# A change to a kernel

A Trainium2 kernel in raw Bass. Each change is traced through the code before it is run; then its result is given, and at the end why.

## The kernel

This version passes the check below.

~~~python
from contextlib import ExitStack
import math
import numpy as np
import concourse.bass as bass
from concourse import mybir
F32 = mybir.dt.float32
F32R = mybir.dt.float32r
BF16 = mybir.dt.bfloat16
I32 = mybir.dt.int32
ALU = mybir.AluOpType
ACT = mybir.ActivationFunctionType
P = 128
B, C, L = 128, 32, 512
N = 64
I = 1376
HB = 4
NBLK = C // HB
TOK = HB * B
LB = L // P
CH = -(-I // P)
TAIL = I - (CH - 1) * P
PAIRS = (CH + 1) // 2
KA, KB = 16, 32
ANGLE, DECAY, SIN, SIN_HALF = 13, 14, 3, 7
M = KB + KA
JC = C // 2
FIRST = 2
LEN0, UNIT, STEPS = M + 1, M + 1 + 4, M + 1 + 4 + KA
CONSTS = STEPS + M
PADK = P - 1
ROW = 640
K_GROUPS = [slice(0, FIRST), slice(FIRST, 6), slice(6, JC)]
WARM = (5, 14)
EARLY, MIDDLE = 2 * P, 5 * P
READ = 1
EMPTY = 2
UP20 = 2.0 ** 20
DOWN20 = 2.0 ** -20
FLOOR = 1.5 * 2.0 ** -6
TOP = 448.0 * 2.0 ** -20
MAGIC = 1.5 * 2.0 ** 23
LOG2E = 1.4426950408889634
LN2_HI = 0.693145751953125
LN2_LO = 0.6931471805599453 - LN2_HI
INV_2PI = 1.0 / (2 * math.pi)
TURN = 6.283185
PI2_1 = 6.28125
PI2_2 = 2 * math.pi - PI2_1
PI_IN = 3.1415925
def width(c):
    return P if c < CH - 1 else TAIL
def pair_rows(e):
    return (P, 2) if e < PAIRS - 1 else (TAIL, 1)
def adaln_ffn_kernel(nc, xT, xn, params, scales, wg_d, wu_d, wd_d, out):
    kpad = nc.dram_tensor("kpad_scratch", (C, ROW), F32, kind="Internal")
    toep_d = bass.AP(kpad, 0, [[HB * ROW, NBLK], [1, P], [ROW, HB], [1, L]])
    with ExitStack() as ctx:
        def sb(name, shape, dt=F32):
            return ctx.enter_context(nc.sbuf_tensor(name, shape, dt))
        def sem(name):
            return ctx.enter_context(nc.semaphore(name))
        def bank(name):
            return ctx.enter_context(nc.psum_tensor(name, [P, 512], F32))
        gate_ps = [bank(f"gate_ps{i}") for i in range(2)]
        up_ps = [bank(f"up_ps{i}") for i in range(2)]
        down_ps = [bank(f"down_ps{i}") for i in range(2)]
        y_ps = [bank(f"y_ps{i}") for i in range(2)]
        wg = sb("wg", [P, LB, I], BF16)
        wu = sb("wu", [P, LB, I], BF16)
        wd = sb("wd", [P, CH, L], BF16)
        prm = sb("prm", [P, 6 * JC + CONSTS])
        sl = sb("sl", [P, 6 + B])
        dsk, cst = prm[:, 5 * JC:6 * JC], prm[:, 6 * JC:]
        scl, leni = sl[:, 0:6], sl[:, 6:].bitcast(I32)
        lenf = sb("lenf", [P, B])
        mask = sb("mask", [P, LB, B])
        fac = sb("fac", [P, 10])
        R_GATE, R_UP, S_GATE, S_UP, S_DOWN, R_DOWN, T_UP, D_GATE, D_UP = range(9)
        sm = sb("sm", [P, 40, JC])
        zrow = sb("zrow", [C, P])
        toep = [sb(f"toep{i}", [P, HB, L]) for i in range(2)]
        xt = [sb(f"xt{i}", [P, HB, L]) for i in range(2)]
        res = [sb(f"res{i}", [P, HB, L]) for i in range(2)]
        ym = [sb(f"ym{i}", [P, L]) for i in range(2)]
        yv = [sb(f"yv{i}", [P, 2, L]) for i in range(2)]
        yc = [sb(f"yc{i}", [P, 2, L]) for i in range(2)]
        yt = [sb(f"yt{i}", [P, 2, L]) for i in range(2)]
        yq = [sb(f"yq{i}", [P, 2, LB, TOK], BF16) for i in range(2)]
        sil = [sb(f"sil{i}", [P, TOK]) for i in range(2)]
        hv = [sb(f"hv{i}", [P, 2, TOK]) for i in range(2)]
        hc = [sb(f"hc{i}", [P, 2, TOK]) for i in range(2)]
        ht = [sb(f"ht{i}", [P, 2, TOK]) for i in range(2)]
        hq = [sb(f"hq{i}", [P, CH, TOK], BF16) for i in range(2)]
        def inside(tile, lo, *shape):
            flat = tile[:].rearrange("p a b -> p (a b)")
            flat = flat if flat.dtype == F32 else flat.bitcast(F32)
            flat = flat[:, lo:lo + math.prod(shape)]
            if len(shape) == 3:
                return flat.rearrange("p (j t m) -> p j t m", t=shape[1], m=shape[2])
            return flat.rearrange("p (j m) -> p j m", m=shape[1])
        turns, whole = inside(res[0], 0, JC, M), inside(res[0], JC * M, JC, M)
        wave = inside(res[1], 0, JC, 2, M)
        dec = inside(hq[0], 0, JC, M)
        gu, gv = inside(hq[1], 0, JC, 2, KA), inside(hq[1], 2 * JC * KA, JC, 2, KA)
        gk = inside(hq[1], 4 * JC * KA, JC, 2, KA)
        krow = inside(hq[1], 6 * JC * KA, C, KB)[0:KA]
        halves = [slice(0, N), slice(N, P)]
        params_in, scales_in = sem("params_in"), sem("scales_in")
        gate_in, up_in = sem("gate_in"), sem("up_in")
        middle_in, weights_in, down_in = sem("middle_in"), sem("weights_in"), sem("down_in")
        xt_in = [sem(f"xt_in{i}") for i in range(2)]
        conv_in = [sem(f"conv_in{i}") for i in range(2)]
        copied = [sem(f"copied{i}") for i in range(2)]
        added = [sem(f"added{i}") for i in range(2)]
        xlast_in = sem("xlast_in")
        chain = sem("chain")
        zeros_set, zeros_in, k_stored = sem("zeros_set"), sem("zeros_in"), [sem(f"k_stored{i}") for i in range(len(K_GROUPS))]
        toep_head = sem("toep_head")
        toep_first = [sem(f"toep_first{h}") for h in range(HB)]
        decay_ready, dec_ready = sem("decay_ready"), sem("dec_ready")
        angle_ready, sines_ready = sem("angle_ready"), sem("sines_ready")
        turns_ready, abs_turns_ready, wave_ready = sem("turns_ready"), sem("abs_turns_ready"), sem("wave_ready")
        g_ready, scales_ready, fac_ready = sem("g_ready"), sem("scales_ready"), sem("fac_ready")
        k_ready, k_copied = sem("k_ready"), sem("k_copied")
        gate_ready, up_ready, silu_done = sem("gate_ready"), sem("up_ready"), sem("silu_done")
        prod_done, abs_ready = sem("prod_done"), sem("abs_ready")
        t_done, hr_done, hq_ready = sem("t_done"), sem("hr_done"), sem("hq_ready")
        y_ready, ym_done, yscaled = sem("y_ready"), sem("ym_done"), sem("yscaled")
        yt_done, yr_done, yq_ready = sem("yt_done"), sem("yr_done"), sem("yq_ready")
        down_ready, out_done, last_done = sem("down_ready"), sem("out_done"), sem("last_done")
        stored = sem("stored")
        def at_least(eng, s, v):
            if not (isinstance(v, int) and v <= 0):
                eng.wait_ge(s, v)
        def k_in_bank(i, half):
            js = K_GROUPS[i]
            bank, lo = (down_ps, gate_ps, down_ps)[i][half], (0, 0, 2 * KB)[i]
            return bank[0:KA, lo:lo + (js.stop - js.start) * KB].rearrange("p (j b) -> p j b", b=KB)
        def rows_of_k(i, half):
            return krow[:].rearrange("p (j f) b -> p j f b", f=2)[:, K_GROUPS[i], half]
        def last_bank(t, cols):
            return gate_ps[0] if cols.start else (y_ps[0], y_ps[1], down_ps[0], down_ps[1])[t]
        block = ctx.enter_context(nc.Block())
        @block.sync
        def _(sp):
            sp.dma_start(prm[:], params).then_inc(params_in, 16)
            sp.dma_start(sl[:], scales).then_inc(scales_in, 16)
            sp.wait_ge(zeros_set, 1)
            sp.dma_start(bass.AP(kpad, 0, [[ROW, C], [1, PADK]]), zrow[:, 0:PADK]).then_inc(zeros_in, 16)
            def load_x_t(g, par):
                sp.dma_start(xt[par][:], xT[g]).then_inc(xt_in[par], 16)
            def load_toep(g, par):
                sp.dma_start(toep[par][:], toep_d[g]).then_inc(conv_in[par], 16)
            def copy_x(g, par):
                sp.dma_start(out[:, bass.ts(g, HB), :], xn[:, bass.ts(g, HB), :]).then_inc(copied[par], 16)
            load_x_t(0, 0)
            load_x_t(1, 1)
            def store_k(b):
                lo, n = 2 * K_GROUPS[b].start, 2 * (K_GROUPS[b].stop - K_GROUPS[b].start)
                sp.wait_ge(k_copied, 2 * (b + 1))
                sp.dma_start(bass.AP(kpad, lo * ROW + PADK, [[KB, KA], [ROW, n], [1, KB]]),
                             krow[:, lo:lo + n, :]).then_inc(k_stored[b], 16)
            store_k(0)
            sp.wait_ge(zeros_in, 16)
            sp.wait_ge(k_stored[0], 16)
            sp.dma_start(toep[0][:, 0, 0:P], toep_d[0, :, 0, 0:P]).then_inc(toep_head, 16)
            sp.dma_start(toep[0][:, 0, P:], toep_d[0, :, 0, P:]).then_inc(toep_first[0], 16)
            for h in range(1, HB):
                sp.dma_start(toep[0][:, h], toep_d[0, :, h]).then_inc(toep_first[h], 16)
            store_k(1)
            sp.wait_ge(k_stored[1], 16)
            load_toep(1, 1)
            store_k(2)
            def next_conv(g, par):
                at_least(sp, y_ready, HB * (g - 1))
                load_x_t(g, par)
                load_toep(g, par)
            sp.wait_ge(y_ready, HB)
            load_x_t(2, 0)
            sp.wait_ge(k_stored[2], 16)
            load_toep(2, 0)
            copy_x(0, 0)
            next_conv(3, 1)
            copy_x(1, 1)
            with sp.Fori(0, (NBLK - 4) // 2) as j:
                for par in range(2):
                    at_least(sp, added[par], 16 * (j + 1))
                    copy_x(2 * j + 2 + par, par)
                    next_conv(2 * j + 4 + par, par)
            sp.wait_ge(added[0], 16 * (NBLK // 2 - 1))
            copy_x(NBLK - 2, 0)
            sp.wait_ge(y_ready, HB * (NBLK - 1))
            sp.dma_start(xt[0][:], xn[:, HB * (NBLK - 1):HB * NBLK, :]).then_inc(xlast_in, 16)
            for t, part, cols in LAST_PARTS:
                sp.wait_ge(last_done, t + part + 1)
                sp.dma_start(out[:, HB * (NBLK - 1) + t, cols], xt[0][:, t, cols]).then_inc(stored, 16)
            sp.wait_ge(stored, 16 * len(LAST_PARTS))
        @block.gpsimd
        def _(pool):
            nc.gpsimd.memset(zrow[:], 0.0).then_inc(zeros_set, 1)
            pool.wait_ge(zeros_in, 16)
            pool.wait_ge(scales_in, 16)
            pool.dma_start(wg[:, :, 0:EARLY], wg_d[:, :, 0:EARLY]).then_inc(gate_in, 16)
            pool.dma_start(wu[:, :, 0:EARLY], wu_d[:, :, 0:EARLY]).then_inc(up_in, 16)
            pool.wait_ge(toep_first[HB - 1], 16)
            pool.dma_start(wg[:, :, EARLY:MIDDLE], wg_d[:, :, EARLY:MIDDLE]).then_inc(middle_in, 16)
            pool.dma_start(wu[:, :, EARLY:MIDDLE], wu_d[:, :, EARLY:MIDDLE]).then_inc(middle_in, 16)
            pool.dma_start(wg[:, :, MIDDLE:], wg_d[:, :, MIDDLE:]).then_inc(weights_in, 16)
            pool.dma_start(wu[:, :, MIDDLE:], wu_d[:, :, MIDDLE:]).then_inc(weights_in, 16)
            pool.wait_ge(conv_in[1], 16)
            pool.dma_start(wd[:, 0:CH - 1, :],
                           wd_d[0:(CH - 1) * P, :].rearrange("(k p) n -> p k n", p=P)).then_inc(down_in, 16)
            pool.dma_start(wd[0:TAIL, CH - 1, :], wd_d[(CH - 1) * P:I, :]).then_inc(down_in, 16)
            def add_to_x(g, par, half):
                at_least(pool, out_done, EMPTY + HB * (g + 1))
                at_least(pool, copied[par], 16 * (half + 1))
                pool.dma_start(out[:, bass.ts(g, HB), :], res[par][:], accum_op=ALU.add).then_inc(added[par], 16)
            add_to_x(0, 0, 0)
            with pool.Fori(0, (NBLK - 4) // 2) as j:
                add_to_x(2 * j + 1, 1, j)
                add_to_x(2 * j + 2, 0, j + 1)
            add_to_x(NBLK - 3, 1, (NBLK - 3) // 2)
            add_to_x(NBLK - 2, 0, (NBLK - 2) // 2)
            pool.wait_ge(added[0], 16 * (NBLK // 2))
            pool.wait_ge(added[1], 16 * (NBLK // 2 - 1))
        @block.scalar
        def _(act):
            def decays(i):
                js = K_GROUPS[i]
                for j in range(js.start, js.stop):
                    last = nc.scalar.activation(dec[:, j], cst[:, 0:M], ACT.Exp, scale=sm[:, DECAY, j:j + 1])
                last.then_inc(dec_ready, 1)
            act.wait_ge(params_in, 16)
            act.wait_ge(decay_ready, 1)
            decays(0)
            act.wait_ge(angle_ready, 1)
            nc.scalar.activation(sm[:, SIN, :], sm[:, ANGLE, :], ACT.Sin)
            nc.scalar.activation(sm[:, SIN_HALF, :], sm[:, ANGLE, :], ACT.Sin, scale=0.5).then_inc(sines_ready, 1)
            def waves(i):
                js = K_GROUPS[i]
                act.wait_ge(turns_ready, i + 1)
                nc.scalar.activation(whole[:, js], turns[:, js], ACT.Abs).then_inc(abs_turns_ready, 1)
                nc.scalar.activation(wave[:, js, 1], turns[:, js], ACT.Sin, scale=-TURN)
                act.wait_ge(abs_turns_ready, i + 1)
                nc.scalar.activation(wave[:, js, 0], whole[:, js], ACT.Sin, bias=cst[:, M:M + 1],
                                     scale=-TURN).then_inc(wave_ready, 1)
            def copy_k(i):
                for half in range(2):
                    act.wait_ge(k_ready, 2 * i + half + 1)
                    nc.scalar.copy(rows_of_k(i, half), k_in_bank(i, half)).then_inc(k_copied, 1)
            waves(0)
            decays(1)
            decays(2)
            copy_k(0)
            act.wait_ge(fac_ready, 1)
            nc.scalar.activation(sil[0][:, 0:1], fac[:, 0:1], ACT.Silu)
            waves(1)
            waves(2)
            copy_k(1)
            def scale_y(g, h):
                m = HB * g + h
                q = h % 2
                at_least(act, ym_done, m + 1)
                at_least(act, yt_done, m - 1)
                nc.scalar.activation(yv[q][:, 0, :], ym[q][:], ACT.Copy, scale=fac[:, D_GATE:D_GATE + 1])
                nc.scalar.activation(yv[q][:, 1, :], ym[q][:], ACT.Copy, scale=fac[:, D_UP:D_UP + 1])
            def magnitude_y(g, h):
                m = HB * g + h
                q = h % 2
                at_least(act, yr_done, m - 1)
                nc.scalar.activation(yc[q][:, 0, :], ym[q][:], ACT.Abs, scale=fac[:, R_GATE:R_GATE + 1])
                nc.scalar.activation(yc[q][:, 1, :], ym[q][:], ACT.Abs,
                                     scale=fac[:, R_UP:R_UP + 1]).then_inc(yscaled, 1)
            def abs_prod(m, e, n):
                w, k = pair_rows(e)
                at_least(act, prod_done, n)
                at_least(act, hr_done, m - 1)
                nc.scalar.activation(hc[e % 2][0:w, 0:k], hv[e % 2][0:w, 0:k], ACT.Abs, scale=UP20).then_inc(abs_ready, 1)
            def down_scaled(g, par, half, t):
                if t == 0:
                    at_least(act, copied[par], 16 * (half + 1))
                at_least(act, down_ready, READ + HB * g + t + 1)
                nc.scalar.activation(res[par][:, t, :], down_ps[t % 2][:], ACT.Copy,
                                     scale=fac[:, S_DOWN:S_DOWN + 1]).then_inc(out_done, 1)
            def slots(g, par, half, first, ahead):
                for c in range(CH):
                    n = CH * g + c
                    b = (par + c) % 2
                    w = width(c)
                    at_least(act, gate_ready, n + 1)
                    at_least(act, prod_done, n - 1)
                    nc.scalar.activation(sil[b][0:w, :], gate_ps[b][0:w, :], ACT.Silu,
                                         scale=fac[0:w, S_GATE:S_GATE + 1]).then_inc(silu_done, 1)
                    if c and c % 2 == 0:
                        abs_prod(PAIRS * g + c // 2 - 1, c // 2 - 1, n)
                    elif c == 0 and not first:
                        abs_prod(PAIRS * g - 1, PAIRS - 1, n)
                    if ahead and c in MAGNITUDE_PLAN and not (first and MAGNITUDE_PLAN[c][1] == 0):
                        magnitude_y(g + 1, MAGNITUDE_PLAN[c][1])
                    if ahead and c in SCALE_PLAN and not (first and SCALE_PLAN[c][1] == 0):
                        scale_y(g + 1, SCALE_PLAN[c][1])
                    if c in OUT_SLOTS and not first:
                        down_scaled(g - 1, 1 - par, half, OUT_SLOTS.index(c))
            act.wait_ge(scales_ready, 1)
            for h in range(HB):
                if h:
                    scale_y(0, h)
                else:
                    act.wait_ge(ym_done, 1)
                magnitude_y(0, h)
            copy_k(2)
            scale_y(1, 0)
            magnitude_y(1, 0)
            slots(0, 0, None, True, 2)
            with act.Fori(0, (NBLK - 4) // 2) as j:
                slots(2 * j + 1, 1, j, False, 2)
                slots(2 * j + 2, 0, j, False, 2)
            slots(NBLK - 3, 1, NBLK // 2 - 2, False, 2)
            slots(NBLK - 2, 0, NBLK // 2 - 2, False, 1)
            slots(NBLK - 1, 1, NBLK // 2 - 1, False, 0)
            abs_prod(PAIRS * NBLK - 1, PAIRS - 1, CH * NBLK)
        @block.tensor
        def _(pe):
            pe.wait_ge(params_in, 16)
            def k_of(i):
                js = K_GROUPS[i]
                pe.wait_ge(g_ready, i + 1)
                for j in range(js.start, js.stop):
                    for t in range(2):
                        for half, rows in enumerate(halves):
                            nc.tensor.matmul(k_in_bank(i, half)[:, j - js.start], gk[rows, j, t],
                                             wave[rows, j, t, 0:KB], start=(j == js.start and t == 0), stop=False)
                for half in range(2):
                    row = slice(N * half, N * half + 1)
                    nc.tensor.matmul(k_in_bank(i, half)[:, :, 0], cst[row, UNIT:UNIT + KA], dsk[row, js],
                                     start=False, stop=True).then_inc(k_ready, 1)
            def warm(count):
                for n in range(count):
                    nc.tensor.matmul(y_ps[n % 2][:], wg[:, 0, 0:P], wg[:, 0:2, 0:EARLY], start=True, stop=True)
            pe.wait_ge(angle_ready, 1)
            for n in range(WARM[0]):
                nc.tensor.matmul(y_ps[n % 2][:, 0:6 * JC + CONSTS], prm[:, 0:P], prm[:], start=True, stop=True)
            k_of(0)
            pe.wait_ge(gate_in, 16)
            warm(WARM[1])
            k_of(1)
            def conv(g, par, half, h, distances):
                m = HB * g + h
                if distances[0] == 0:
                    if isinstance(m, int) and m < HB:
                        pe.wait_ge(toep_first[h] if h else toep_head, 16)
                    elif h == 0:
                        at_least(pe, conv_in[par], 16 * (half + par))
                    if h == 0:
                        at_least(pe, xt_in[par], 16 * (half + 1))
                    at_least(pe, ym_done, m - 1)
                for d in distances:
                    if d == 1 and isinstance(m, int) and m == 0:
                        pe.wait_ge(toep_first[0], 16)
                    last = nc.tensor.matmul(y_ps[h % 2][:, d * P:L], toep[par][:, h, d * P:(d + 1) * P],
                                            xt[par][:, h, 0:L - d * P], start=(d == 0), stop=(d == 2))
                if d == 2:
                    last.then_inc(y_ready, 1)
            def down_part(g, par, c):
                for s in range(HB * c, HB * (c + 1)):
                    t, k = divmod(s, CH)
                    w = width(k)
                    if t == 0:
                        at_least(pe, hq_ready, PAIRS * g + k // 2 + 1)
                    if k == 0:
                        at_least(pe, out_done, EMPTY + HB * g + t - 1)
                    mm = nc.tensor.matmul(down_ps[t % 2][:], hq[par][0:w, k, t * P:(t + 1) * P],
                                          wd[0:w, k, :], start=(k == 0), stop=(k == CH - 1))
                    if k == CH - 1:
                        mm.then_inc(down_ready, 1)
            def by_channel(h):
                pe.wait_ge(yq_ready, h + 1)
                cols = slice(h * B, (h + 1) * B)
                for c in range(2):
                    for ps, wt, version, ready in ((gate_ps, wg, 0, gate_ready), (up_ps, wu, 1, up_ready)):
                        for k in range(LB):
                            mm = nc.tensor.matmul(ps[c][:, cols], wt[:, k, c * P:(c + 1) * P],
                                                  yq[0][:, version, k, cols], start=(k == 0), stop=(k == LB - 1))
                        if h == HB - 1:
                            mm.then_inc(ready, 1)
            def slots(g, par, half, down, ahead):
                for c in range(CH):
                    n = CH * g + c
                    b = (par + c) % 2
                    w = width(c)
                    if not (isinstance(n, int) and n < 2):
                        if c * P == MIDDLE and not down:
                            pe.wait_ge(weights_in, 32)
                        at_least(pe, silu_done, n - 1)
                        at_least(pe, prod_done, n - 1)
                        for lo, hi in (((0, HB - 1), (HB - 1, HB)) if c == 0 else ((0, HB),)):
                            if c == 0:
                                at_least(pe, yq_ready, HB * g + hi)
                            cols = slice(lo * B, hi * B)
                            for ps, wt, version, ready in ((gate_ps, wg, 0, gate_ready), (up_ps, wu, 1, up_ready)):
                                for k in range(LB):
                                    mm = nc.tensor.matmul(ps[b][0:w, cols], wt[:, k, c * P:c * P + w],
                                                          yq[par][:, version, k, cols], start=(k == 0), stop=(k == LB - 1))
                                if hi == HB:
                                    mm.then_inc(ready, 1)
                    for step, h, distances in CONV_PLAN.get(c, ()):
                        if step <= ahead and (down or (step, h) != (1, 1)):
                            conv(g + step, (par + step) % 2, half + (1 if step == 2 else par), h, distances)
                    if down:
                        down_part(g - 1, 1 - par, c)
            for h in range(HB):
                conv(0, 0, 0, h, [0, 1, 3, 2])
            k_of(2)
            pe.wait_ge(k_copied, 4)
            pe.wait_ge(up_in, 16)
            by_channel(0)
            conv(1, 1, 0, 0, [0, 1, 3, 2])
            by_channel(1)
            conv(1, 1, 0, 1, [0, 1, 3, 2])
            by_channel(2)
            by_channel(3)
            pe.wait_ge(middle_in, 32)
            slots(0, 0, 0, False, 2)
            pe.wait_ge(k_copied, 2 * len(K_GROUPS))
            pe.wait_ge(down_in, 32)
            with pe.Fori(0, (NBLK - 4) // 2) as j:
                slots(2 * j + 1, 1, j, True, 2)
                slots(2 * j + 2, 0, j + 1, True, 2)
            slots(NBLK - 3, 1, (NBLK - 3) // 2, True, 2)
            slots(NBLK - 2, 0, (NBLK - 2) // 2, True, 1)
            slots(NBLK - 1, 1, None, True, 0)
            full = slice(0, L)
            for t, chunks, cols in ((0, range(6), full), (1, range(6), full), (0, range(6, 8), full), (1, range(6, 8), full),
                                    (2, range(6), full), (0, range(8, CH), full), (1, range(8, CH), full),
                                    (2, range(6, CH), full), (3, range(CH), slice(0, L // 2)),
                                    (3, range(CH), slice(L // 2, L))):
                for k in chunks:
                    w = width(k)
                    if t == 0:
                        pe.wait_ge(hq_ready, PAIRS * (NBLK - 1) + k // 2 + 1)
                    if t >= 2 and k == 0:
                        pe.wait_ge(out_done, EMPTY + HB * (NBLK - 1) + t - 3)
                    mm = nc.tensor.matmul(last_bank(t, cols)[:, cols], hq[1][0:w, k, t * P:(t + 1) * P],
                                          wd[0:w, k, cols], start=(k == 0), stop=(k == CH - 1))
                    if k == CH - 1:
                        mm.then_inc(down_ready, 1)
        @block.vector
        def _(dve):
            v = nc.vector
            done = [0]
            def did(ins):
                done[0] += 1
                ins.then_inc(chain, 1)
                return done[0]
            def after(tag):
                dve.wait_ge(chain, tag)
            def link(ins):
                after(did(ins))
            def s(i, n=1):
                return sm[:, i:i + n, :]
            def f(i):
                return fac[:, i:i + 1]
            def sc(i):
                return scl[:, i:i + 1]
            v.memset(fac[:], 0.0).then_inc(out_done, EMPTY)
            dve.wait_ge(params_in, 16)
            pr = prm[:, 0:5 * JC].rearrange("p (f h) -> p f h", f=5)
            ai, cc = pr[:, 2:3, :], pr[:, 3:5, :]
            dt, ar, decay = s(8), s(9), s(DECAY)
            thetas, kt, r = s(15, 3), s(0, 3), s(10, 3)
            x, kx, rx, qx, two_x, less = s(19), s(20), s(21), s(22), s(23), s(24)
            expm1, expx, norm, half = s(25), s(26), s(27), s(28)
            c_ai, c_ar, g = s(29, 2), s(31, 2), s(33, 2)
            gre, gim = s(33), s(34)
            sr, si, g_sr, g_si = s(35), s(36), s(29, 2), s(31, 2)
            def both(ap):
                return ap.broadcast_to([P, 2, JC])
            ex, ek, er, eq, two_k = pr[:, 0:2, :], s(0, 2), s(2, 2), s(4, 2), s(6, 2)
            e = did(v.tensor_scalar(ex, ex, -87.0, 88.0, ALU.max, ALU.min))
            v.tensor_tensor(c_ai, cc, both(ai), ALU.mult)
            after(e)
            e = did(v.tensor_scalar(ek, ex, LOG2E, MAGIC, ALU.mult, ALU.add))
            v.scalar_tensor_tensor(half, ai, 0.5, ai, ALU.mult, ALU.mult)
            after(e)
            e = did(v.tensor_scalar(ek, ek, MAGIC, None, ALU.subtract))
            after(e)
            e = did(v.scalar_tensor_tensor(er, ek, -LN2_HI, ex, ALU.mult, ALU.add))
            after(e)
            e = did(v.scalar_tensor_tensor(er, ek, -LN2_LO, er, ALU.mult, ALU.add))
            v.tensor_scalar(two_k.bitcast(I32), ek, 127.0, 2.0 ** 23, ALU.add, ALU.mult)
            after(e)
            e = did(v.tensor_scalar(eq, er, 1.0 / math.factorial(7), None, ALU.mult))
            dve.wait_ge(scales_in, 16)
            v.reciprocal(f(R_GATE), sc(0))
            after(e)
            e = did(v.scalar_tensor_tensor(eq, eq, 1.0 / math.factorial(6), er, ALU.add, ALU.mult))
            v.reciprocal(f(R_UP), sc(1))
            after(e)
            e = did(v.scalar_tensor_tensor(eq, eq, 1.0 / math.factorial(5), er, ALU.add, ALU.mult))
            v.reciprocal(f(R_DOWN), sc(2)).then_inc(down_ready, READ)
            after(e)
            e = did(v.scalar_tensor_tensor(eq, eq, 1.0 / math.factorial(4), er, ALU.add, ALU.mult))
            v.scalar_tensor_tensor(f(S_GATE), sc(0), UP20, sc(3), ALU.mult, ALU.mult)
            after(e)
            e = did(v.scalar_tensor_tensor(eq, eq, 1.0 / math.factorial(3), er, ALU.add, ALU.mult))
            v.tensor_tensor(f(T_UP), sc(1), sc(4), ALU.mult)
            after(e)
            e = did(v.scalar_tensor_tensor(eq, eq, 1.0 / math.factorial(2), er, ALU.add, ALU.mult))
            v.scalar_tensor_tensor(f(S_DOWN), sc(2), UP20, sc(5), ALU.mult, ALU.mult)
            after(e)
            e = did(v.scalar_tensor_tensor(eq, eq, 1.0, er, ALU.add, ALU.mult))
            v.tensor_tensor(f(S_UP), f(T_UP), f(R_DOWN), ALU.mult)
            v.tensor_scalar(f(D_GATE), f(R_GATE), DOWN20, None, ALU.mult)
            after(e)
            e = did(v.scalar_tensor_tensor(s(8, 2), eq, 1.0, two_k, ALU.add, ALU.mult))
            v.tensor_scalar(f(D_UP), f(R_UP), DOWN20, None, ALU.mult).then_inc(fac_ready, 1)
            after(e)
            v.scalar_tensor_tensor(decay, ar, -1.0, dt, ALU.mult, ALU.mult).then_inc(decay_ready, 1)
            a = did(v.tensor_tensor(s(15), ai, dt, ALU.mult))
            v.tensor_tensor(s(16), ai, dt, ALU.mult)
            after(a)
            a = did(v.tensor_scalar(s(17), s(15), float(KB), None, ALU.mult))
            dve.wait_ge(decay_ready, 1)
            b = did(v.tensor_scalar(x, decay, -87.0, None, ALU.max))
            def in_steps(ap):
                return ap.rearrange("p j (t m) -> p j t m", m=KA)
            def tau_by_j(js):
                return r[:, :, js].rearrange("p t (j o) -> p j t o", o=1).broadcast_to([P, js.stop - js.start, 3, KA])
            def steps(js):
                table = cst[:, STEPS:CONSTS].rearrange("p (o t m) -> p o t m", o=1, m=KA)
                return table.broadcast_to([P, js.stop - js.start, 3, KA])
            after(a)
            a = did(v.tensor_scalar(kt, thetas, INV_2PI, MAGIC, ALU.mult, ALU.add))
            after(b)
            b = did(v.tensor_scalar(kx, x, LOG2E, MAGIC, ALU.mult, ALU.add))
            after(a)
            a = did(v.tensor_scalar(kt, kt, MAGIC, None, ALU.subtract))
            after(b)
            b = did(v.tensor_scalar(kx, kx, MAGIC, None, ALU.subtract))
            after(a)
            a = did(v.scalar_tensor_tensor(r, kt, -PI2_1, thetas, ALU.mult, ALU.add))
            after(b)
            b = did(v.scalar_tensor_tensor(rx, kx, -LN2_HI, x, ALU.mult, ALU.add))
            after(a)
            a = did(v.scalar_tensor_tensor(r, kt, -PI2_2, r, ALU.mult, ALU.add))
            after(b)
            b = did(v.scalar_tensor_tensor(rx, kx, -LN2_LO, rx, ALU.mult, ALU.add))
            after(a)
            v.tensor_scalar(s(ANGLE), s(10), PI_IN, -PI_IN, ALU.min, ALU.max).then_inc(angle_ready, 1)
            js = K_GROUPS[0]
            a = did(v.tensor_tensor(in_steps(turns[:, js]), tau_by_j(js), steps(js), ALU.mult))
            after(b)
            b = did(v.tensor_scalar(qx, rx, 1.0 / math.factorial(7), None, ALU.mult))
            after(a)
            a = did(v.tensor_scalar(whole[:, js], turns[:, js], MAGIC, MAGIC, ALU.add, ALU.subtract))
            after(b)
            b = did(v.scalar_tensor_tensor(qx, qx, 1.0 / math.factorial(6), rx, ALU.add, ALU.mult))
            after(a)
            v.tensor_tensor(turns[:, js], turns[:, js], whole[:, js], ALU.subtract).then_inc(turns_ready, 1)
            after(b)
            b = did(v.scalar_tensor_tensor(qx, qx, 1.0 / math.factorial(5), rx, ALU.add, ALU.mult))
            c = did(v.scalar_tensor_tensor(norm, ar, 0.5, ar, ALU.mult, ALU.mult))
            after(b)
            b = did(v.scalar_tensor_tensor(qx, qx, 1.0 / math.factorial(4), rx, ALU.add, ALU.mult))
            v.tensor_tensor(c_ar, cc, both(ar), ALU.mult)
            after(b)
            b = did(v.scalar_tensor_tensor(qx, qx, 1.0 / math.factorial(3), rx, ALU.add, ALU.mult))
            c = did(v.tensor_tensor(norm, norm, half, ALU.add))
            after(b)
            b = did(v.scalar_tensor_tensor(qx, qx, 1.0 / math.factorial(2), rx, ALU.add, ALU.mult))
            v.tensor_scalar(two_x.bitcast(I32), kx, 127.0, 2.0 ** 23, ALU.add, ALU.mult)
            after(b)
            b = did(v.scalar_tensor_tensor(qx, qx, 1.0, rx, ALU.add, ALU.mult))
            c = did(v.reciprocal(norm, norm))
            after(b)
            b = did(v.tensor_tensor(qx, qx, two_x, ALU.mult))
            v.tensor_scalar(less, two_x, -1.0, None, ALU.add)
            v.tensor_tensor(gre, s(30), s(31), ALU.subtract)
            c = did(v.tensor_tensor(gim, s(29), s(32), ALU.add))
            after(c)
            b = did(v.tensor_tensor(expm1, qx, less, ALU.add))
            dve.wait_ge(sines_ready, 1)
            a = did(v.scalar_tensor_tensor(sr, s(SIN_HALF), -2.0, s(SIN_HALF), ALU.mult, ALU.mult))
            after(b)
            b = did(v.tensor_scalar(expx, expm1, 1.0, None, ALU.add))
            c = did(v.tensor_tensor(g, g, both(norm), ALU.mult))
            after(b)
            a = did(v.tensor_tensor(sr, sr, expx, ALU.mult))
            b = did(v.tensor_tensor(si, s(SIN), expx, ALU.mult))
            after(a)
            a = did(v.tensor_tensor(sr, sr, expm1, ALU.add))
            after(b)
            b = did(v.tensor_tensor(g_si, g, both(si), ALU.mult))
            after(a)
            a = did(v.tensor_tensor(g_sr, g, both(sr), ALU.mult))
            after(a)
            v.tensor_tensor(s(38), s(29), s(32), ALU.add)
            a = did(v.tensor_tensor(s(39), s(31), s(30), ALU.subtract))
            def pair_by_j(ap, js, m):
                n = js.stop - js.start
                return ap[:, :, js].rearrange("p (o t) j -> p j t o", t=1).broadcast_to([P, n, 2, m])
            def g_of(i):
                js = K_GROUPS[i]
                n = js.stop - js.start
                dve.wait_ge(wave_ready, i + 1)
                dve.wait_ge(dec_ready, i + 1)
                after(a)
                w = did(v.tensor_tensor(wave[:, js], wave[:, js],
                                        dec[:, js].rearrange("p j (t m) -> p j t m", t=1).broadcast_to([P, n, 2, M]),
                                        ALU.mult))
                after(w)
                v.tensor_tensor(gu[:, js], wave[:, js, :, KB:], pair_by_j(s(38), js, KA), ALU.mult)
                w = did(v.tensor_tensor(gv[:, js], wave[:, js, :, KB:], pair_by_j(s(39), js, KA), ALU.mult))
                after(w)
                v.tensor_tensor(gk[:, js, 0], gu[:, js, 0], gv[:, js, 1], ALU.add)
                v.tensor_tensor(gk[:, js, 1], gv[:, js, 0], gu[:, js, 1], ALU.subtract).then_inc(g_ready, 1)
            g_of(0)
            js = K_GROUPS[1]
            w = did(v.tensor_tensor(in_steps(turns[:, js]), tau_by_j(js), steps(js), ALU.mult))
            last = did(v.tensor_copy(lenf[:], leni))
            after(w)
            w = did(v.tensor_scalar(whole[:, js], turns[:, js], MAGIC, MAGIC, ALU.add, ALU.subtract))
            after(last)
            v.tensor_scalar(mask[:, 0, :], lenf[:], cst[:, LEN0:LEN0 + 1], None, ALU.is_gt)
            after(w)
            v.tensor_tensor(turns[:, js], turns[:, js], whole[:, js], ALU.subtract).then_inc(turns_ready, 1)
            js = K_GROUPS[2]
            w = did(v.tensor_tensor(in_steps(turns[:, js]), tau_by_j(js), steps(js), ALU.mult))
            v.tensor_scalar(mask[:, 1, :], lenf[:], cst[:, LEN0 + 1:LEN0 + 2], None, ALU.is_gt)
            after(w)
            w = did(v.tensor_scalar(whole[:, js], turns[:, js], MAGIC, MAGIC, ALU.add, ALU.subtract))
            v.tensor_scalar(mask[:, 2, :], lenf[:], cst[:, LEN0 + 2:LEN0 + 3], None, ALU.is_gt)
            after(w)
            v.tensor_tensor(turns[:, js], turns[:, js], whole[:, js], ALU.subtract).then_inc(turns_ready, 1)
            v.tensor_scalar(mask[:, 3, :], lenf[:], cst[:, LEN0 + 3:LEN0 + 4], None, ALU.is_gt).then_inc(scales_ready, 1)
            g_of(1)
            g_of(2)
            dve.wait_ge(scales_ready, 1)
            def mask_y(g, h):
                m = HB * g + h
                q = h % 2
                at_least(dve, y_ready, m + 1)
                at_least(dve, yscaled, m - 1)
                v.tensor_tensor(ym[q][:], y_ps[q][:], mask[:].rearrange("p k b -> p (k b)"),
                                ALU.mult).then_inc(ym_done, 1)
            def sum_y(g, h):
                m = HB * g + h
                q = h % 2
                at_least(dve, yscaled, m + 1)
                v.scalar_tensor_tensor(yt[q][:], yc[q][:], FLOOR, yv[q][:], ALU.max, ALU.add).then_inc(yt_done, 1)
            def yq_of(par, h):
                return yq[par][:, :, :, h * B:(h + 1) * B].rearrange("p v k b -> p (v k) b")
            def round_y(g, par, h):
                m = HB * g + h
                q = h % 2
                at_least(dve, yt_done, m + 1)
                at_least(dve, up_ready, CH * (g - 1))
                v.scalar_tensor_tensor(yq_of(par, h), yc[q][:].rearrange("p v (k b) -> p (v k) b", k=LB), FLOOR,
                                       yt[q][:].rearrange("p v (k b) -> p (v k) b", k=LB), ALU.max, ALU.subtract,
                                       reverse1=True).then_inc(yr_done, 1)
            def clip_y(g, par, h):
                at_least(dve, yr_done, HB * g + h + 1)
                v.tensor_scalar(yq_of(par, h), yq_of(par, h), TOP, -TOP, ALU.min, ALU.max).then_inc(yq_ready, 1)
            def product(n, m, par, c):
                b, w = (par + c) % 2, width(c)
                at_least(dve, silu_done, n + 1)
                at_least(dve, up_ready, n + 1)
                if c % 2 == 0:
                    at_least(dve, t_done, m - 1)
                v.scalar_tensor_tensor(hv[c // 2 % 2][0:w, c % 2], up_ps[b][0:w, :], fac[0:w, S_UP:S_UP + 1],
                                       sil[b][0:w, :], ALU.mult, ALU.mult).then_inc(prod_done, 1)
            def rounded_sum(m, e):
                w, k = pair_rows(e)
                at_least(dve, abs_ready, m + 1)
                at_least(dve, hr_done, m - 1)
                v.scalar_tensor_tensor(ht[e % 2][0:w, 0:k], hc[e % 2][0:w, 0:k], FLOOR, hv[e % 2][0:w, 0:k],
                                       ALU.max, ALU.add).then_inc(t_done, 1)
            def rounded(m, g, par, e):
                w, k = pair_rows(e)
                at_least(dve, t_done, m + 1)
                if e == 0:
                    at_least(dve, down_ready, READ + HB * (g - 1))
                v.scalar_tensor_tensor(hq[par][0:w, 2 * e:2 * e + k, :], hc[e % 2][0:w, 0:k], FLOOR,
                                       ht[e % 2][0:w, 0:k], ALU.max, ALU.subtract, reverse1=True).then_inc(hr_done, 1)
            def clip(m, par, e):
                w, k = pair_rows(e)
                at_least(dve, hr_done, m + 1)
                part = hq[par][0:w, 2 * e:2 * e + k, :]
                v.tensor_scalar(part, part, TOP, -TOP, ALU.min, ALU.max).then_inc(hq_ready, 1)
            def residual(t, ps, part, cols):
                if t == 0:
                    dve.wait_ge(xlast_in, 16)
                dve.wait_ge(down_ready, READ + HB * (NBLK - 1) + t + part + 1)
                v.scalar_tensor_tensor(xt[0][:, t, cols], ps[:, cols], f(S_DOWN), xt[0][:, t, cols],
                                       ALU.mult, ALU.add).then_inc(last_done, 1)
            def slots(g, par, first, ahead):
                for c in range(CH):
                    n = CH * g + c
                    m = PAIRS * g + c // 2
                    product(n, m, par, c)
                    if c % 2 == 0 and c:
                        rounded_sum(m - 1, c // 2 - 1)
                    if c == 0 and not first:
                        rounded_sum(m - 1, PAIRS - 1)
                        rounded(m - 2, g - 1, 1 - par, PAIRS - 2)
                    if c == 1 and not first:
                        rounded(m - 1, g - 1, 1 - par, PAIRS - 1)
                    if first and c == 0:
                        sum_y(1, 0)
                    elif first and c == 1:
                        round_y(1, 1, 0)
                        clip_y(1, 1, 0)
                    elif c in MASK_PLAN and MASK_PLAN[c][0] <= ahead:
                        mask_y(g + MASK_PLAN[c][0], MASK_PLAN[c][1])
                    if c == 1 and not first:
                        clip(m - 2, 1 - par, PAIRS - 2)
                        clip(m - 1, 1 - par, PAIRS - 1)
                    if c % 2 and c > 1:
                        rounded(m - 1, g, par, c // 2 - 1)
                    if ahead and c in SUM_PLAN and not (first and SUM_PLAN[c] == 0):
                        sum_y(g + 1, SUM_PLAN[c])
                    if c >= 4 and c % 2 == 0:
                        clip(m - 2, par, c // 2 - 2)
                    if ahead and c in ROUND_PLAN and not (first and ROUND_PLAN[c] == 0):
                        round_y(g + 1, 1 - par, ROUND_PLAN[c])
                    if ahead and c in CLIP_PLAN and not (first and CLIP_PLAN[c] == 0):
                        clip_y(g + 1, 1 - par, CLIP_PLAN[c])
            mask_y(0, 0)
            dve.wait_ge(ym_done, 1)
            v.tensor_scalar(yv[0][:, 0, :], ym[0][:], f(D_GATE), None, ALU.mult)
            link(v.tensor_scalar(yv[0][:, 1, :], ym[0][:], f(D_UP), None, ALU.mult))
            mask_y(0, 1)
            sum_y(0, 0)
            round_y(0, 0, 0)
            mask_y(0, 2)
            clip_y(0, 0, 0)
            sum_y(0, 1)
            round_y(0, 0, 1)
            mask_y(0, 3)
            clip_y(0, 0, 1)
            sum_y(0, 2)
            round_y(0, 0, 2)
            clip_y(0, 0, 2)
            sum_y(0, 3)
            mask_y(1, 0)
            round_y(0, 0, 3)
            clip_y(0, 0, 3)
            mask_y(1, 1)
            dve.wait_ge(k_ready, 2 * len(K_GROUPS))
            slots(0, 0, True, 2)
            for stored_k in k_stored:
                dve.wait_ge(stored_k, 16)
            with dve.Fori(0, (NBLK - 4) // 2) as j:
                slots(2 * j + 1, 1, False, 2)
                slots(2 * j + 2, 0, False, 2)
            slots(NBLK - 3, 1, False, 2)
            slots(NBLK - 2, 0, False, 1)
            slots(NBLK - 1, 1, False, 0)
            last = PAIRS * NBLK - 1
            rounded(last - 1, NBLK - 1, 1, PAIRS - 2)
            rounded_sum(last, PAIRS - 1)
            clip(last - 1, 1, PAIRS - 2)
            rounded(last, NBLK - 1, 1, PAIRS - 1)
            clip(last, 1, PAIRS - 1)
            for t, part, cols in LAST_PARTS:
                residual(t, last_bank(t, cols), part, cols)
CONV_PLAN = {
    7: [(2, 0, [0])], 8: [(2, 0, [1, 3])], 9: [(2, 0, [2]), (2, 1, [0])], 10: [(2, 1, [1, 3])],
    0: [(1, 1, [2])], 1: [(1, 2, [0])], 2: [(1, 2, [1, 3])], 3: [(1, 2, [2]), (1, 3, [0])],
    4: [(1, 3, [1, 3])], 5: [(1, 3, [2])],
}
MASK_PLAN = {9: (2, 0), 0: (1, 1), 3: (1, 2), 5: (1, 3)}
SCALE_PLAN = {0: (1, 0), 1: (1, 1), 4: (1, 2), 6: (1, 3)}
MAGNITUDE_PLAN = {1: (1, 0), 2: (1, 1), 5: (1, 2), 7: (1, 3)}
SUM_PLAN = {2: 0, 3: 1, 6: 2, 8: 3}
ROUND_PLAN = {3: 0, 4: 1, 7: 2, 9: 3}
CLIP_PLAN = {3: 0, 4: 1, 7: 2, 9: 3}
OUT_SLOTS = [3, 6, 9, 10]
LAST_PARTS = [(0, 0, slice(0, L)), (1, 0, slice(0, L)), (2, 0, slice(0, L)),
              (HB - 1, 0, slice(0, L // 2)), (HB - 1, 1, slice(L // 2, L))]
def trig_constants():
    t = np.zeros((P, CONSTS), np.float32)
    t[:, 0:KB] = np.arange(KB)
    t[:, KB:M] = KB * np.arange(KA)
    t[:, M] = math.pi / 2
    t[:, LEN0:UNIT] = np.arange(P)[:, None] + P * np.arange(LB)[None, :]
    t[:, STEPS:] = np.concatenate([np.arange(KB), np.arange(KA)]) / (2 * math.pi)
    t[0, UNIT] = t[N, UNIT] = 1.0
    return t
def kernel(**inputs):
    import concourse.bacc as bacc
    from concourse.bass_utils import run_bass_kernel_spmd
    a = {k: np.asarray(v) for k, v in inputs.items()}
    x = a["x"]
    xt = x.transpose(1, 2, 0).reshape(NBLK, HB, LB, P, B)[:, :, :, ::-1, :]
    xt = xt.transpose(0, 3, 1, 2, 4).reshape(NBLK, P, HB, L)
    def by_channel(z):
        return z.reshape(JC, 2, N).transpose(1, 2, 0).reshape(P, JC)
    log_dt = np.broadcast_to(a["L0_cond_log_dt"][:, None], (C, N))
    params = np.concatenate([by_channel(z) for z in (
        log_dt, a["L0_cond_log_A_real"], a["L0_cond_A_imag"], a["L0_cond_C"][..., 0], a["L0_cond_C"][..., 1],
        np.broadcast_to(a["L0_cond_D"][:, None], (C, N)))] + [trig_constants()], axis=1)
    scales = np.stack([a[f"L0_ffn_{n}"].reshape(()) for n in
                       ("gate_in_scale", "up_in_scale", "down_in_scale", "gate_w_scale", "up_w_scale", "down_w_scale")])
    lengths = a["itok_B_78_3631"].astype(np.int32).view(np.float32)
    scales = np.broadcast_to(np.concatenate([scales.astype(np.float32), lengths])[None, :], (P, 6 + B))
    def by_k(w):
        return w.T.reshape(LB, P, I).transpose(1, 0, 2)
    arrays = {
        "in_xT": xt, "in_x": x, "in_params": params, "in_scales": scales,
        "in_gate": by_k(a["L0_ffn_gate_w"]), "in_up": by_k(a["L0_ffn_up_w"]), "in_down": a["L0_ffn_down_w"].T,
    }
    nc = bacc.Bacc("TRN2", target_bir_lowering=False, num_devices=1)
    arrays = {k: np.ascontiguousarray(z) for k, z in arrays.items()}
    args = [nc.dram_tensor(k, z.shape, mybir.dt.from_np(z.dtype), kind="ExternalInput").ap() for k, z in arrays.items()]
    args.append(nc.dram_tensor("out", (B, C, L), F32, kind="ExternalOutput").ap())
    adaln_ffn_kernel(nc, *args)
    r = run_bass_kernel_spmd(nc, [arrays], core_ids=[0])
    return r.results[0]["out"]
~~~

## The check

Each version is built for the chip and then run in the instruction-level simulator with its race detector on. The run must end, and the outputs must be finite and agree with the reference within bounds. A version can fail by a data race, a semaphore race, a deadlock, NaN or inf, wrong values, a read of memory that it has not written, or a refusal by the build. The simulator fills memory that was never written with NaN and refuses most reads of bytes that still belong to an earlier tile.

## Change 1, to the kernel above

~~~diff
--- before.py
+++ after.py
@@ -21,6 +21,7 @@
 TAIL = I - (CH - 1) * P
 PAIRS = (CH + 1) // 2
 KA, KB = 16, 32
+AHEAD = 12
 ANGLE, DECAY, SIN, SIN_HALF = 13, 14, 3, 7
 M = KB + KA
 JC = C // 2
@@ -154,7 +155,6 @@
             def copy_x(g, par):
                 sp.dma_start(out[:, bass.ts(g, HB), :], xn[:, bass.ts(g, HB), :]).then_inc(copied[par], 16)
             load_x_t(0, 0)
-            load_x_t(1, 1)
             def store_k(b):
                 lo, n = 2 * K_GROUPS[b].start, 2 * (K_GROUPS[b].stop - K_GROUPS[b].start)
                 sp.wait_ge(k_copied, 2 * (b + 1))
@@ -167,6 +167,7 @@
             sp.dma_start(toep[0][:, 0, P:], toep_d[0, :, 0, P:]).then_inc(toep_first[0], 16)
             for h in range(1, HB):
                 sp.dma_start(toep[0][:, h], toep_d[0, :, h]).then_inc(toep_first[h], 16)
+            load_x_t(1, 1)
             store_k(1)
             sp.wait_ge(k_stored[1], 16)
             load_toep(1, 1)
@@ -202,9 +203,9 @@
             pool.wait_ge(scales_in, 16)
             pool.dma_start(wg[:, :, 0:EARLY], wg_d[:, :, 0:EARLY]).then_inc(gate_in, 16)
             pool.dma_start(wu[:, :, 0:EARLY], wu_d[:, :, 0:EARLY]).then_inc(up_in, 16)
-            pool.wait_ge(toep_first[HB - 1], 16)
             pool.dma_start(wg[:, :, EARLY:MIDDLE], wg_d[:, :, EARLY:MIDDLE]).then_inc(middle_in, 16)
             pool.dma_start(wu[:, :, EARLY:MIDDLE], wu_d[:, :, EARLY:MIDDLE]).then_inc(middle_in, 16)
+            pool.wait_ge(toep_first[HB - 1], 16)
             pool.dma_start(wg[:, :, MIDDLE:], wg_d[:, :, MIDDLE:]).then_inc(weights_in, 16)
             pool.dma_start(wu[:, :, MIDDLE:], wu_d[:, :, MIDDLE:]).then_inc(weights_in, 16)
             pool.wait_ge(conv_in[1], 16)
@@ -225,14 +226,15 @@
             pool.wait_ge(added[1], 16 * (NBLK // 2 - 1))
         @block.scalar
         def _(act):
-            def decays(i):
-                js = K_GROUPS[i]
+            def decays(js):
                 for j in range(js.start, js.stop):
                     last = nc.scalar.activation(dec[:, j], cst[:, 0:M], ACT.Exp, scale=sm[:, DECAY, j:j + 1])
                 last.then_inc(dec_ready, 1)
+            act.wait_ge(out_done, EMPTY)
+            nc.scalar.activation(sil[0][:, 0:1], fac[:, 0:1], ACT.Exp)
             act.wait_ge(params_in, 16)
             act.wait_ge(decay_ready, 1)
-            decays(0)
+            decays(K_GROUPS[0])
             act.wait_ge(angle_ready, 1)
             nc.scalar.activation(sm[:, SIN, :], sm[:, ANGLE, :], ACT.Sin)
             nc.scalar.activation(sm[:, SIN_HALF, :], sm[:, ANGLE, :], ACT.Sin, scale=0.5).then_inc(sines_ready, 1)
@@ -249,9 +251,10 @@
                     act.wait_ge(k_ready, 2 * i + half + 1)
                     nc.scalar.copy(rows_of_k(i, half), k_in_bank(i, half)).then_inc(k_copied, 1)
             waves(0)
-            decays(1)
-            decays(2)
+            decays(K_GROUPS[1])
+            decays(slice(K_GROUPS[2].start, AHEAD))
             copy_k(0)
+            decays(slice(AHEAD, JC))
             act.wait_ge(fac_ready, 1)
             nc.scalar.activation(sil[0][:, 0:1], fac[:, 0:1], ACT.Silu)
             waves(1)
@@ -343,7 +346,6 @@
             k_of(0)
             pe.wait_ge(gate_in, 16)
             warm(WARM[1])
-            k_of(1)
             def conv(g, par, half, h, distances):
                 m = HB * g + h
                 if distances[0] == 0:
@@ -408,16 +410,18 @@
                             conv(g + step, (par + step) % 2, half + (1 if step == 2 else par), h, distances)
                     if down:
                         down_part(g - 1, 1 - par, c)
-            for h in range(HB):
+            conv(0, 0, 0, 0, [0, 1, 3, 2])
+            k_of(1)
+            for h in range(1, HB):
                 conv(0, 0, 0, h, [0, 1, 3, 2])
             k_of(2)
             pe.wait_ge(k_copied, 4)
             pe.wait_ge(up_in, 16)
             by_channel(0)
+            by_channel(1)
             conv(1, 1, 0, 0, [0, 1, 3, 2])
-            by_channel(1)
+            by_channel(2)
             conv(1, 1, 0, 1, [0, 1, 3, 2])
-            by_channel(2)
             by_channel(3)
             pe.wait_ge(middle_in, 32)
             slots(0, 0, 0, False, 2)
@@ -603,7 +607,7 @@
                 js = K_GROUPS[i]
                 n = js.stop - js.start
                 dve.wait_ge(wave_ready, i + 1)
-                dve.wait_ge(dec_ready, i + 1)
+                dve.wait_ge(dec_ready, (1, 2, 4)[i])
                 after(a)
                 w = did(v.tensor_tensor(wave[:, js], wave[:, js],
                                         dec[:, js].rearrange("p j (t m) -> p j t m", t=1).broadcast_to([P, n, 2, M]),
~~~

### Trace

1. Hunks in the diff's order.
 - `AHEAD = 12` is a new constant.
 - sync: `load_x_t(1, 1)` moves after the four `toep[0]` loads (`xt[1]`, `xt_in[1]`).
 - gpsimd: `pool.wait_ge(toep_first[HB - 1], 16)` moves below the two `middle_in` loads (`wg`, `wu`).
 - scalar: `decays` takes a slice. A new `act.wait_ge(out_done, EMPTY)` and a new Exp activation read `fac[:, 0:1]` and write `sil[0][:, 0:1]`.
 - scalar: group 2 decays are split at 12 around `copy_k(0)` (`dec`, `dec_ready`).
 - tensor: `k_of(1)` moves after the first conv (`gate_ps`, `y_ps[0]`).
 - tensor: `by_channel(1)` and `by_channel(2)` each move ahead of a conv (`gate_ps`, `up_ps`, `y_ps`).
 - vector: `g_of` waits `dec_ready` at (1, 2, 4).

2. Load of `xt[1]`. The first reader is `conv(1, 1, 0, 0, ...)`, which with h = 0 runs `at_least(pe, xt_in[par], 16 * (half + 1))`, that is 16. Later loads come from `next_conv(3, 1)`, after `y_ready` 8, which covers all convs of block 1. The sync queue before the move waits `k_copied` 2, `zeros_in` and `k_stored[0]`, none of which needs `xt[1]`. No cycle.

3. Pool wait. The middle loads write columns 256 to 639 of `wg` and `wu`. `warm` reads `wg[:, 0, 0:P]` and columns 0 to 255, and `by_channel` reads columns 0 to 255, so nothing overlaps. The two loads share `middle_in` and the only wait is for 32. The moved wait still precedes the remaining weight loads. Closed.

4. Decays. `dec_ready` increments are now: group 0 gives 1, group 1 gives 2, j 6 to 11 gives 3, j 12 to 15 gives 4. `g_of(2)` reads j 6 to 15 and waits for 4; `g_of(1)` reads j 2 to 5 and waits for 2. All increments come from one strict FIFO engine, so the counts name the right instructions.
 Can the last decays wait on something that itself needs them? `copy_k(0)` needs `k_ready` 1 and 2 from `k_of(0)`, which needs `g_ready` 1, from `g_of(0)`, which needs `dec_ready` 1 and `wave_ready` 1. Neither needs the tail. Closed.

5. PE order of `k_of(1)`. The first conv waits `toep_head`, which needs `k_stored[0]`, which needs `k_copied` 2, which needs `k_of(0)`: issued earlier. It also waits `xt_in[0]`. Then `k_of(1)` waits `g_ready` 2, which depends on ACT's `waves(1)` and DVE's `g_of(1)`, neither of which needs PE beyond `k_of(0)`. ACT's `copy_k(1)` waits `k_ready` 4, met after `k_of(1)`.
 The conv with h = 2 waits `ym_done` 1, which DVE gives in `mask_y(0, 0)` after `g_of(2)` and `scales_ready`; that path needs `wave_ready` 3 and `dec_ready` 4, both ahead of `copy_k(1)` on ACT. No cycle. `k_of(1)` uses `gate_ps` and the conv uses `y_ps`, so no bank is shared. `k_of(2)` reuses `down_ps`, already read by `copy_k(0)` because the conv's `toep_head` follows `k_copied` 2.

6. `by_channel` order. `by_channel(1)` waits `yq_ready` 2, from `clip_y(0, 0, 1)`, which stands after `mask_y(0, 3)` on DVE and needs `y_ready` 4; all four convs of block 0 are earlier. Then conv m = 4 waits `ym_done` 3.
 `by_channel(2)` waits `yq_ready` 3; `clip_y(0, 0, 2)` stands before `mask_y(1, 0)`, so it does not need conv m = 4. Conv m = 5 waits `ym_done` 4. `by_channel(3)` waits 4, and `clip_y(0, 0, 3)` is after `mask_y(1, 0)`, which needs `y_ready` 5, already issued. `mask_y(1, 1)` needs 6, also issued. Closed without a cycle.

7. The new Exp, as to its operands. `fac` is fp32 in SBUF and initialised by `v.memset(fac[:], 0.0).then_inc(out_done, EMPTY)`. ACT waits for 2. Other `out_done` increments come from ACT's own `down_scaled`, far later in the same queue, so only the memset can meet the wait. Exp of 0 is 1, or of another finite value if the read is late; `sil[0]` is rewritten by Silu before product reads it. No garbage input and no semaphore race.

8. The new Exp, as to what follows on `fac[:, 0:1]`. `R_GATE` is index 0 of `range(9)`, so `f(R_GATE)` is `fac[:, 0:1]`, exactly the bytes read. DVE later executes `v.reciprocal(f(R_GATE), sc(0))`. Is that write held until ACT has read? DVE's waits between memset and reciprocal are `dve.wait_ge(params_in, 16)`, a series of `after(e)` on `chain`, and `dve.wait_ge(scales_in, 16)`.
 `params_in` and `scales_in` are raised by sync-engine DMAs which wait on nothing before issue. `chain` is raised only by DVE. None of the three carries any signal from ACT. DVE's first waits for ACT signals are `sines_ready` and later, after the reciprocal.

9. Does another edge order the pair the other way, the reciprocal before the read? ACT's only wait in front of the Exp is `out_done` at 2, met by the memset alone. `fac_ready`, which orders the old Silu preload after the reciprocals, is waited on much later. So ACT's read of `fac[:, 0:1]` and DVE's write of `fac[:, 0:1]` have no order in either direction. The Trainium skill's architecture page states that engines run independently and are ordered only by semaphores, so a long parameter DMA makes an early read likely but orders nothing. The before version had no such pair, because its first ACT read of `fac` followed `fac_ready`.

10. Weighing. The moved DMAs, the split decays and the reordered PE work all close on printed waits. The one open pair is the warm-up Exp's read of `fac` column 0 against the reciprocal into `R_GATE`. It touches identical bytes on two engines with no semaphore between them on any schedule. The value read is discarded, so outputs would stay right; the forecast is that the race detector reports a data race on `fac`.

Verdict before the run: it fails with a data race (chance of passing: 12 in 100).

### Result

The version failed with a data race.

~~~text
RaceCondition: Single-core race (core 0)
WRITE(fac) without proper synchronization with prior op READ(fac) which is Activation instruction #1, but this WRITE is only synchronized with Activation instructions through #0.
Prior Instruction I-234 : ACT Activation wait:S[out_done]>=2 out=[dt.float32@sil0_set:[[512, 128], [1, 1]]] in=[dt.float32@fac_set:[[10, 128], [1, 1]], 0, 1, 0] func=ActivationFunctionType.Exp 
Current Instruction I-2451 : DVE Reciprocal wait:S[scales_in]>=16 out=[dt.float32@fac_set:[[10, 128], [1, 1]]] in=[dt.float32@sl_set:[[134, 128], [1, 1]]] 
~~~

## Trying a fix

Step 8 found it: READ(fac) is the warm-up Exp I-234, WRITE(fac) the reciprocal I-2451 into R_GATE, whose scales_in wait carries nothing from ACT. The Exp needs a zero that nothing rewrites; column 9 of fac is memset and lies past `range(9)`.

~~~diff
--- before.py
+++ after.py
@@ -232,5 +232,5 @@
                 last.then_inc(dec_ready, 1)
             act.wait_ge(out_done, EMPTY)
-            nc.scalar.activation(sil[0][:, 0:1], fac[:, 0:1], ACT.Exp)
+            nc.scalar.activation(sil[0][:, 0:1], fac[:, 9:10], ACT.Exp)
             act.wait_ge(params_in, 16)
             act.wait_ge(decay_ready, 1)
~~~

Columns 0 to 8 take every later write to fac, so after the memset column 9 is only read, and out_done at 2 orders that read. No count or space changes. The write to sil[0] precedes the Silu preload on ACT, with the path through k_ready between them. The remaining risk is a fault in the reordered PE work that the early stop hid; the waits traced there close, so passing is likely. Chance of passing: 90 in 100.

The patched version passed the check.

The run confirms that reading column 9 cures the fault for the check: after the memset nothing writes that column. It adds no wait and gives up no overlap or part of the change. The moved loads, split decays and reordered matmuls passed together, so no one of them is proven alone. The patched version was not run on a chip. It is not the only mend: a semaphore raised by the Exp and awaited by DVE before `v.reciprocal(f(R_GATE), sc(0))` would also order the pair (not run). Nor need the Exp read a zero, since its result is overwritten.

## Why change 1 failed

The rule, from the message and the Trainium skill's architecture page: a write needs a semaphore order after another engine's earlier read of its bytes; order after the memset is not enough. Before the change ACT first read `fac` at the Silu preload, behind `fac_ready`, which follows the reciprocals on DVE. A chip's output would not suffer: ACT rewrites that column of `sil[0]` with Silu before `product` reads it (not run).

On a chip. Only the checker objects to this; by the code and the pages no harm to the result on a chip follows (not run).

The trace in hindsight. The forecast before the first run was right. Step 8 decided it, by matching `R_GATE` index 0 with `fac[:, 0:1]` and finding no ACT signal in DVE's waits; step 9 excluded the opposite order. One count is false: step 1 speaks of "the four `toep[0]` loads", but the sync queue issues five, two for row 0 and one for each of rows 1 to 3; no conclusion rests on it. Step 7's "another finite value" rests on a guess, since the size of `gate_in_scale` is not printed; the race does not depend on it. The patched version keeps the moved loads, split decays and PE reordering, so its pass agrees with the closures in steps 2 to 6 under the simulator.

To carry over. When a read is added on one engine, such as a dummy activation that preloads a table, list every later write to the bytes it reads as well as the earlier one: a wait on the initialising memset does not hold back another engine's next write.
